# A change to a kernel

A Trainium2 kernel in raw Bass. Each change is traced through the code before it is run; then its result is given, and at the end why.

## The inputs

The reference program's inputs, by name, type and shape:

~~~text
x: float32 [4, 256, 256]
ctx_512: float32 [4, 256, 64]
g_xattn: float32 [2]
g_ffn: float32 [2]
L0_xattn_Wq: float32 [64, 64]
L0_xattn_Wk: float32 [64, 64]
L0_xattn_gamma_raw: float32 []
L0_ffn_gate_w: float32 [64, 256]
L0_ffn_w13: float32 [64, 256, 256]
L0_ffn_w2: float32 [64, 256, 128]
L1_xattn_Wq: float32 [256, 256]
L1_xattn_Wkv_expand: float32 [512, 64]
L1_xattn_Wout: float32 [256, 256]
L1_ffn_gate_w: float32 [8, 256]
L1_ffn_w_gate: float32 [8, 128, 256]
L1_ffn_w_up: float32 [8, 128, 256]
L1_ffn_w_down: float32 [8, 256, 128]
L1_ffn_sh_gate: float32 [256, 256]
L1_ffn_sh_up: float32 [256, 256]
L1_ffn_sh_down: float32 [256, 256]
L1_ffn_se_gate_w: float32 [1, 256]
~~~

## The kernel

This version passes the check below. Parts that the changes do not touch are left out, as marked.

~~~python
from contextlib import ExitStack
import concourse.bass as bass
from concourse import mybir
F32 = mybir.dt.float32
BF16 = mybir.dt.bfloat16
I32 = mybir.dt.int32
F32R = mybir.dt.float32r
ACT = mybir.ActivationFunctionType
ALU = mybir.AluOpType
AX = mybir.AxisListType
ds = bass.ds
P = 128
B, N, D = 4, 256, 256
DC = 64
T = B * N
TT = T // P
BT = N // P
KC = D // P
E0, TOP0 = 64, 8
I0 = 128
CAP = 192
SP_ = CAP // 2
SLOTS = E0 * CAP
# ... lines 24 to 29 left out
NH, HD = 16, 16
HP = 32
HG, GH = NH * HP // P, P // HP
HS = 64
UNITS = NH * HS // P
# ... lines 35 to 40 left out
LOWEST = -3.0e38
POW_AT = 2
SIM_SCALE = 1.0 / 16.0
HEAD_SCALE = HD ** -0.5
# ... lines 45 to 47 left out
    def done(self, ins):
        self.n += 1
        ins.then_inc(self.sem, 1)
    def wait(self, behind=0):
        self.eng.wait_ge(self.sem, self.n - behind)
# ... lines 53 to 56 left out
def gated_block(nc, xs, ys, x, ctxT, raw, wqk0, gate0, wexp, wq1, wk1, wv1, wo1, gate1, wgu1, wd1, spread, cf, cb, out):
    with ExitStack() as ctx:
        def sb(name, shape, dt=F32):
            return ctx.enter_context(nc.sbuf_tensor(name, shape, dt))
        def sem(name):
            return ctx.enter_context(nc.semaphore(name))
# ... lines 63 to 69 left out
        WO1 = sb("WO1", [P, KC, D])
        GATE1 = sb("GATE1", [P, KC, E1 + 1])
        with ExitStack() as early:
            WGU1 = early.enter_context(nc.sbuf_tensor("WGU1", [P, NF, KC, 2, P], F32))
        PP = sb("PP", [P, 2 * GH, N + P])
        XH = sb("XH", [P, KC, N], F32R)
        XL = sb("XL", [P, KC, N], F32R)
        XB3 = sb("XB3", [P, KC * N])
# ... lines 78 to 88 stand in the diff
        MOE = sb("MOE", [P, TT, D])
        K8 = sb("K8", [P, TT, TOP0])
        IDX = sb("IDX", [P, TT, TOP0], I32)
        W8 = sb("W8", [P, TT, TOP0])
        with ExitStack() as early:
            def sb_early(name, shape):
                return early.enter_context(nc.sbuf_tensor(name, shape, F32))
            XNT = sb_early("XNT", [P, KC, T])
# ... lines 97 to 99 left out
            C0M = sb_early("C0M", [P, TT, E0])
            C0X = sb_early("C0X", [P, TT, E0])
            WR = sb_early("WR", [P, RING, 3 * D])
            XE = sb_early("XE", [SP_, XRING, 2, D])
            XTE = sb_early("XTE", [P, 2, KC, CAP])
            SGE = sb_early("SGE", [P, 2, CAP])
            HE = sb_early("HE", [P, 2, CAP])
            OE = sb_early("OE", [SP_, 3, 2, D])
# ... lines 108 to 114 stand in the diff
        WGL = sb("WGL", [P, NF, KC, 2, P], F32R)
        QK = sb("QK", [P, 2, N])
        SIM = sb("SIM", [P, BT, N])
        TH = sb("TH", [P, BT, N])
        WORK = sb("WORK", [P, BT, N])
        TOP = sb("TOP", [P, BT, 8])
        AM = sb("AM", [P, BT, N])
        BASE = sb("BASE", [P, BT, N])
# ... lines 123 to 145 left out
        ODD = GB[:, 1, 0:6, :].rearrange("p (s k) n -> p s (k n)", s=3).rearrange("p s (t n) -> p s t n", t=BT)
        SIMS, THS, BASES = ((first[:, :, :], ODD[:, i, :, :]) for i, first in enumerate((SIM, TH, BASE)))
        CTB = sb("CTB", [DC, N])
        X2, X3, FA, OUT, SG1, H1, XR = BASE, SIM, TH, WORK, AM, XW, QK
        XN3 = EQ.rearrange("p j e -> p (j e)").rearrange("p (t d) -> p t d", t=BT)
        XF = X[:, :, :].rearrange("p t d -> p (t d)")
        OS = XF[:, 0:HG * N].rearrange("p (g n) -> p g n", g=HG)
        ONT = XF[:, HG * N:HG * N + BT * D].rearrange("p (t d) -> p t d", t=BT)
# ... lines 154 to 161 stand in the diff
        TP = sb("TP", [P, BT, 8])
        T8 = sb("T8", [P, BT, 8])
        EG = sb("EG", [P, BT, 16])
        ZP = sb("ZP", [P, 1])
        CM = sb("CM", [P, BT, E1 + 1])
        GS = sb("GS", [P, BT, 8])
        PS = ctx.enter_context(nc.psum_tensor("PS", [P, 8, 512], F32))
        def bank(i, **dims):
            shape = PS[:, i, :]
            return shape
        psQK = PS[:, 0, :].rearrange("p (a n) -> p a n", a=2)
        psS = PS[:, 1, :].rearrange("p (a n) -> p a n", a=2)
        psT = PS[:, 2, :].rearrange("p (a n) -> p a n", a=2)
        psX = PS[:, 3, :].rearrange("p (a n) -> p a n", a=2)
        psL = PS[:, 4, 0:BT * E0].rearrange("p (a n) -> p a n", a=BT)
        psR = PS[:, 5, 0:BT * E0].rearrange("p (a n) -> p a n", a=BT)
        psN = PS[:, 6, 0:E0]
        psXE = [PS[:, i, 0:KC * CAP].rearrange("p (k n) -> p k n", k=KC) for i in range(2)]
        psGE = [PS[:, 2 + i, 0:2 * CAP].rearrange("p (a n) -> p a n", a=2) for i in range(2)]
        psOE = [PS[0:SP_, 4 + i, :].rearrange("p (r n) -> p r n", r=2) for i in range(2)]
        psKc = PS[:, 3, :].rearrange("p (a n) -> p a n", a=2)
        psQc = PS[:, 4, :].rearrange("p (a n) -> p a n", a=2)
# ... lines 184 to 190 stand in the diff
        psNT = PS[:, 2, :].rearrange("p (a n) -> p a n", a=2)
        psY = psV = psX2 = psX3 = PS[:, 4, :].rearrange("p (a n) -> p a n", a=2)
        psG = PS[:, 4, 0:BT * (E1 + 1)].rearrange("p (a n) -> p a n", a=BT)
        psGU = PS[:, 5:7, :].rearrange("p s (a n) -> p s a n", a=2)
        psW = PS[:, 7, :].rearrange("p (a n) -> p a n", a=2)
        names = """loaded_ctx loaded_x loaded_raw loaded_gate0 loaded_l1 tanh_done scalars_done
            projected qk_copied scores_done sim_copied th_ready masked summed xn_ready xn_flipped
            xnt_copied logits_done max_ready exp_done dve_scalar dve_mix act_mix x1_kept
            stats_ready rs_ready coef_ready base_ready var_ready rsx_ready half_set eps_added
# ... lines 200 to 206 stand in the diff
        w_loaded = [sem(f"w_loaded{i}") for i in range(2)]
        wr_loaded = [sem(f"wr_loaded{i}") for i in range(RING)]
        xe_loaded = [sem(f"xe_loaded{i}") for i in range(XRING)]
        oe_stored = [sem(f"oe_stored{i}") for i in range(3)]
        gathered = [[sem(f"gathered{i}_{j}") for j in range(TOP0)] for i in range(BT)]
        def expert_steps(eng, step, first, last):
            for e in first:
                step(0, e)
            with eng.Fori(0, (E0 - 4) // RING) as turn:
# ... lines 216 to 225 left out
        def _(sp):
            sp.dma_start(RAW[:, :], raw.to_broadcast([P, 5])).then_inc(S["loaded_raw"], 16)
            sp.dma_start(CT[:, :], ctxT).then_inc(S["loaded_ctx"], 16)
            sp.dma_start(WQK0[:, :, :], wqk0).then_inc(S["loaded_ctx"], 16)
            sp.dma_start(X[:, :, :], x.rearrange("(t p) d -> p t d", p=P)).then_inc(S["loaded_x"], 16)
            sp.dma_start(CF[:, :], cf).then_inc(S["loaded_gate0"], 16)
            sp.dma_start(GATE0[:, :, :], gate0).then_inc(S["loaded_gate0"], 16)
            sp.dma_start(CB[:, :, :], cb).then_inc(S["loaded_gate0"], 16)
            sp.wait_ge(S["zero_set"], 1)
            for i in range(SLOTS // (8 * P)):
                sp.dma_start(xs[i * 8 * P:(i + 1) * 8 * P, :].rearrange("(p r) d -> p (r d)", p=P), ZERO)\
                  .then_inc(S["zeroed"], 16)
            for dst, src in ((WQ1[:, :, :, :], wq1), (WK1[:, :, :], wk1), (WV1[:, :], wv1), (WO1[:, :, :], wo1),
                             (GATE1[:, :, :], gate1), (SPREADB[:, :, :, :], spread), (WGU1[:, :, :, :, :], wgu1), (WD1[:, :, :], wd1)):
                sp.dma_start(dst, src).then_inc(S["loaded_l1"], 16)
            for i in range(RING):
                sp.dma_start(WR[:, i, :], wexp[i * P:(i + 1) * P, :]).then_inc(wr_loaded[i], 16)
            def load_slots(turn, place):
                e = turn * RING + place
                sp.dma_start(XE[:, place % XRING, :, :], xs[ds(e * CAP, CAP), :].rearrange("(p r) d -> p r d", r=2))\
                  .then_inc(xe_loaded[place % XRING], 16)
            sp.wait_ge(S["scattered"], 16 * TT * TOP0)
            for e in range(XRING):
                load_slots(0, e)
            def step(turn, place):
                e = turn * RING + place
                fixed = isinstance(turn, int)
                if not fixed or e - 1 + XRING < E0:
                    sp.wait_ge(S["xt_flipped"], e)
                    load_slots(turn, place - 1 + XRING)
                if not fixed or 0 <= e - 2 < E0 - RING:
                    sp.wait_ge(S["oe_done"], e - 1)
                    sp.dma_start(WR[:, (place - 2) % RING, :], wexp[ds((e + (RING - 2)) * P, P), :])\
# ... lines 259 to 261 left out
            with sp.Fori(0, 4) as turn:
# ... lines 263 to 266 left out
            for i in range(3):
                sp.wait_ge(oe_stored[i], 16 * len(range(i, E0, 3)))
            sp.sem_inc(S["all_stored"], 1)
            sp.wait_ge(S["flag_ready"], 1)
            with sp.If(sp.value_load(FLAG[0:1, 0:1])):
                sp.wait_ge(S["he_done"], E0)
                for s in range(2):
                    sp.dma_start(WE[:, s, :], wexp[s * P:(s + 1) * P, :]).then_inc(w_loaded[s], 16)
                with sp.Fori(1, E0 // 2) as i:
# ... lines 276 to 284 stand in the diff
            nc.gpsimd.memset(ZERO, 0.0).then_inc(S["zero_set"], 1)
            nc.gpsimd.memset(MINUS_HALF[:, :], -0.5).then_inc(S["half_set"], 1)
            pool.wait_ge(S["half_set"], 1)
            pool.wait_ge(S["stats_ready"], 1)
            nc.gpsimd.tensor_scalar(RSX[:, :, 3:4], MVX[:, :, 1:2], EPS, None, ALU.add).then_inc(S["eps_added"], 1)
            pool.wait_ge(S["eps_added"], 1)
            nc.gpsimd.tensor_tensor(RSX[:, :, 0:1], RSX[:, :, 3:4], MINUS_HALF[:, :].unsqueeze(2), ALU.pow).then_inc(S["rsx_ready"], 1)
            nc.gpsimd.memset(VA[:, :, :, :], 0.0).then_inc(S["pool_set"], 1)
            pool.wait_ge(S["pool_set"], 1)
            nc.gpsimd.memset(VA[:, :, :, HD:HD + 1], 1.0).then_inc(S["pool_set"], 1)
# ... lines 295 to 297 left out
            def norm_scale(b):
# ... lines 299 to 301 left out
                nc.gpsimd.tensor_tensor(RS[:, :, 0:1], RS[:, :, 3:4], MINUS_HALF[:, 0:BT].unsqueeze(2), ALU.pow).then_inc(S["rs_ready"], 1)
            norm_scale(0)
            pool.wait_ge(S["zeroed"], 16 * (SLOTS // (8 * P)))
            for t in range(TT):
                pool.wait_ge(S["xn_ready"], t // BT + 1)
                pool.wait_ge(S["idx_ready"], t // BT + 1)
                for j in range(TOP0):
                    if t % BT == BT - 1 and j == POW_AT and t // BT + 1 < B:
# ... lines 310 to 314 left out
            nc.gpsimd.tensor_copy(CTB[:, :], CT[:, 0:N]).then_inc(S["e_ctx"], 1)
# ... lines 316 to 322 left out
            for b in range(B):
# ... lines 324 to 327 left out
                if b:
                    pool.wait_ge(S["e_v"], b)
                    nc.gpsimd.tensor_copy(CTB[:, :], CT[:, b * N:(b + 1) * N]).then_inc(S["e_ctx"], 1)
        @block.tensor
        def _(pe):
            mm = nc.tensor.matmul
            pe.wait_ge(S["loaded_ctx"], 32)
            def scores(b):
                pe.wait_ge(S["qk_copied"], b)
                for a in range(2):
                    last = mm(psQK[:, a, :], WQK0[:, a, :], CT[:, b * N:(b + 1) * N], start=True, stop=True)
# ... lines 339 to 341 left out
                for t in range(BT):
                    last = mm(psS[:, t, :], QK[:, 0, t * P:(t + 1) * P], QK[:, 1, :], start=True, stop=True)
                last.then_inc(S["scores_done"], 1)
            def mix(b):
                pe.wait_ge(S["base_ready"], b + 1)
                pe.wait_ge(S["x1_kept"], b)
                for t in range(BT):
                    mm(psT[:, t, :], ident, BASES[b % 2][:, t, :], start=True, stop=False)
                    if t == 0:
                        pe.wait_ge(S["masked"], b + 1)
                    mm(psT[:, t, :], ident, AM[:, t, :], start=False, stop=False)
                    for c in range(BT):
                        last = mm(psT[:, t, c * P:(c + 1) * P], AM[:, c, t * P:(t + 1) * P], ident, start=False, stop=(c == BT - 1))
                last.then_inc(S["summed"], 1)
            def logits(b):
                pe.wait_ge(S["xn_ready"], b + 1)
                pe.wait_ge(S["xnt_copied"], b)
                for k in range(KC):
                    for t in range(BT):
                        last = nc.tensor.transpose(psX[:, k, t * P:(t + 1) * P], XNA[:, b * BT + t, k * P:(k + 1) * P], ident)
# ... lines 362 to 365 left out
                for t in range(BT):
                    for k in range(KC):
                        last = mm(psL[:, t, :], XNT[:, k, (b * BT + t) * P:(b * BT + t + 1) * P], GATE0[:, k, :], start=(k == 0), stop=(k == KC - 1))
                last.then_inc(S["logits_done"], 1)
            def ranks(b):
                pe.wait_ge(S["mask_ready"], b + 1)
                pe.wait_ge(S["idx_ready"], b)
                for t in range(BT):
                    n = b * BT + t
                    for m in range(n):
                        mm(psR[:, t, :], onesb, MB[:, m, :], start=(m == 0), stop=False)
                    last = mm(psR[:, t, :], before, MB[:, n, :], start=(n == 0), stop=True)
# ... lines 378 to 381 left out
            for b in range(B):
# ... lines 383 to 385 left out
                if b + 2 < B:
                    scores(b + 2)
            for n in range(TT):
                last = mm(psN, onesb, MB[:, n, :], start=(n == 0), stop=(n == TT - 1))
            last.then_inc(S["counted"], 1)
            def flip(turn, place):
# ... lines 392 to 395 left out
                for k in range(KC):
                    for r in range(2):
                        last = nc.tensor.transpose(psXE[place % 2][:, k, r * SP_:(r + 1) * SP_],
                                                   XE[:, place % XRING, r, k * P:(k + 1) * P], ident[0:SP_, 0:SP_])
                last.then_inc(S["xt_flipped"], 1)
            def gate_up(turn, place):
# ... lines 402 to 407 left out
                for a in range(2):
                    for k in range(KC):
                        last = mm(psGE[place % 2][:, a, :], W13[:, k, a, :], XTE[:, place % 2, k, :], start=(k == 0), stop=(k == KC - 1))
                last.then_inc(S["gue_done"], 1)
            def down_slots(turn, place):
# ... lines 413 to 416 left out
                for r in range(2):
                    last = mm(psOE[place % 2][:, r, :], HE[:, place % 2, r * SP_:(r + 1) * SP_], WR[:, place % RING, 2 * D:3 * D],
# ... lines 419 to 429 left out
            def all_tokens():
                with pe.Fori(0, E0 // 2) as i:
                    for s in range(2):
# ... lines 433 to 435 left out
                        for q in range(2):
                            pe.wait_ge(S["h_done"], (i * 2 + s) * 2 + q)
                            for a in range(2):
                                for k in range(KC):
                                    last = mm(PS[:, a, :], W13[:, k, a, :], XNT[:, k, q * 512:(q + 1) * 512],
# ... lines 441 to 443 left out
                            for t in range(4):
# ... lines 445 to 449 left out
                                mm(PS[:, 4 + t, 0:D], HH[:, q, t * P:(t + 1) * P], W2,
# ... lines 451 to 458 left out
            def spread(dst, part, which):
                for g in range(UNITS):
                    for i in range(2):
                        last = mm(dst[:, g, :], SPREAD[:, which + i, g % (UNITS // KC), :], part[:, i, g // (UNITS // KC), :],
                                  start=(i == 0), stop=(i == 1))
                return last
            def keys(b):
                pe.wait_ge(S["e_ctx"], b + 1)
                for m in range(KC):
                    last = mm(psKc[:, m, :], WK1[:, m, :], CTB[:, :], start=True, stop=True)
                last.then_inc(S["e_k"], 1)
            def spread_keys(b):
                pe.wait_ge(S["e_spread"], 1)
                pe.wait_ge(S["e_lo_k"], b + 1)
                spread(psK, KP, 0).then_inc(S["e_k_spread"], 1)
            def values(b):
                for t in range(BT):
                    last = mm(psV[:, t, :], CTB[:, t * P:(t + 1) * P], WV1[:, :], start=True, stop=True)
                last.then_inc(S["e_v"], 1)
            def down(f, c):
                pe.wait_ge(S["e_h"], f * NF + c + 1)
                pe.wait_ge(S["e_acc"], f * NF + c)
                for t in range(BT):
                    last = mm(psW[:, t, :], H1[:, c % 2, t * P:(t + 1) * P], WD1[:, c, :], start=True, stop=True)
                last.then_inc(S["e_down"], 1)
            def chunk(f, c):
                if c == 0:
                    pe.wait_ge(S["e_xl"], f + 1)
                if c >= 2:
                    pe.wait_ge(S["e_h"], f * NF + c - 1)
                for a in range(2):
                    for k in range(KC):
                        dst = psGU[:, c % 2, a, :]
                        mm(dst, WGH[:, c, k, a, :], XH[:, k, :], start=(k == 0), stop=False)
                        mm(dst, WGH[:, c, k, a, :], XL[:, k, :], start=False, stop=False)
                        last = mm(dst, WGL[:, c, k, a, :], XH[:, k, :], start=False, stop=(k == KC - 1))
# ... lines 495 to 500 stand in the diff
                        chunk(f, c)
                fill(0)
                pe.wait_ge(S["e_xn"], b + 1)
                pe.wait_ge(S["e_va"], b + 1)
                pe.wait_ge(S["e_gmax"], b)
                for k in range(KC):
                    for t in range(BT):
                        last = nc.tensor.transpose(psX2[:, k, t * P:(t + 1) * P], XN[:, t, k * P:(k + 1) * P], ident)
                last.then_inc(S["e_flip"], 1)
                fill(1)
                pe.wait_ge(S["e_xt"], b + 1)
                for m in range(KC):
                    for k in range(KC):
                        last = mm(psQc[:, m, :], WQ1[:, k, m, :], XB[:, k, :], start=(k == 0), stop=(k == KC - 1))
                last.then_inc(S["e_q"], 1)
                fill(2)
                pe.wait_ge(S["e_ks"], b + 1)
                pe.wait_ge(S["e_lo_q"], b + 1)
                spread(psQ, QP, 2).then_inc(S["e_q_spread"], 1)
                fill(3)
                pe.wait_ge(S["e_qs"], b * 4 + 4)
                for u in range(UNITS):
                    if u >= 2:
# ... lines 524 to 543 stand in the diff
                        for j in range(GH):
                            last = mm(psO[j * HP:(j + 1) * HP, g, c * P:N], VA[:, c, g * GH + j, :],
# ... lines 546 to 560 stand in the diff
                fill(8)
                pe.wait_ge(S["e_os"], b + 1)
                for t in range(BT):
                    for g in range(HG):
                        last = nc.tensor.transpose(PS[:, t, g * P:(g + 1) * P], OS[:, g, t * P:(t + 1) * P], ident)
                last.then_inc(S["e_ot"], 1)
                fill(9)
                pe.wait_ge(S["e_ont"], (b + 1) * BT)
                for k in range(KC):
                    for t in range(BT):
                        last = nc.tensor.transpose(psNT[:, k, t * P:(t + 1) * P], ONT[:, t, k * P:(k + 1) * P], ident)
# ... lines 572 to 575 left out
                for t in range(BT):
                    for k in range(KC):
                        last = mm(psY[:, t, :], ON[:, k, t * P:(t + 1) * P], WO1[:, k, :], start=(k == 0), stop=(k == KC - 1))
                last.then_inc(S["e_y"], 1)
                if ahead:
                    keys(b + 1)
                    pe.wait_ge(S["e_x3"], b + 1)
                    values(b + 1)
                    spread_keys(b + 1)
                    pe.wait_ge(S["e_va"], b + 2)
                pe.wait_ge(S["e_xn3"], b + 1)
                for k in range(KC):
                    for t in range(BT):
                        last = nc.tensor.transpose(psX3[:, k, t * P:(t + 1) * P], XN3[:, t, k * P:(k + 1) * P], ident)
                last.then_inc(S["e_flip3"], 1)
                pe.wait_ge(S["e_xt3"], b + 1)
                for t in range(BT):
                    for k in range(KC):
                        last = mm(psG[:, t, :], XB3[:, k * N + t * P:k * N + (t + 1) * P], GATE1[:, k, :], start=(k == 0), stop=(k == KC - 1))
# ... lines 595 to 598 left out
            pe.wait_ge(S["e_zeros"], 1)
            turn(0, None, True)
            pe.wait_ge(S["e_wl"], 2)
            with pe.Fori(0, B - 2) as f:
                turn(f + 1, f, True)
            turn(B - 1, B - 2, False)
            for c in range(NF):
                chunk(B - 1, c)
            down(B - 1, NF - 1)
        @block.scalar
        def _(act):
            A = nc.scalar
            act.wait_ge(S["loaded_raw"], 16)
            A.activation(SC[:, 0:1], RAW[:, 0:1], ACT.Tanh, scale=0.5).then_inc(S["tanh_done"], 1)
            A.activation(SC[:, 1:5], RAW[:, 1:5], ACT.Tanh).then_inc(S["tanh_done"], 1)
            def scores(b):
                act.wait_ge(S["projected"], b + 1)
                A.copy(QK[:, :, :], psQK).then_inc(S["qk_copied"], 1)
# ... lines 617 to 619 left out
                A.mul(SIMS[b % 2], psS, SIM_SCALE).then_inc(S["sim_copied"], 1)
                act.wait_ge(S["sim_copied"], b + 1)
                A.activation(THS[b % 2], SIMS[b % 2], ACT.Tanh, scale=0.5).then_inc(S["act_mix"], 1)
                act.wait_ge(S["act_mix"], b + 1)
                act.wait_ge(S["scalars_done"], 1)
                A.activation(THS[b % 2], THS[b % 2], ACT.Identity, scale=SC[:, 5:6], bias=SC[:, 5:6]).then_inc(S["th_ready"], 1)
            def base(b):
# ... lines 627 to 629 left out
                for t in range(BT):
                    n = b * BT + t
                    last = A.activation(BASES[b % 2][:, t, :], X[:, n, :], ACT.Identity, scale=RSX[:, n, 1:2], bias=RSX[:, n, 2:3])
# ... lines 633 to 637 left out
            for b in range(B):
                act.wait_ge(S["summed"], b + 1)
                A.copy(X1[:, b * BT:(b + 1) * BT, :], psT).then_inc(S["x1_kept"], 1)
                act.wait_ge(S["xn_flipped"], b + 1)
                A.copy(XNT[:, :, b * N:(b + 1) * N], psX).then_inc(S["xnt_copied"], 1)
                act.wait_ge(S["mask_ready"], b + 1)
                for t in range(BT):
                    n = b * BT + t
                    last = A.activation(C0[:, n, :], psL[:, t, :], ACT.Exp, bias=SM[:, n, 0:1], accum_out=SM[:, n, 1:2])
                last.then_inc(S["exp_done"], 1)
                if b + 2 < B:
                    scores(b + 2)
                    base(b + 2)
            A.preload_act_table(ACT.Silu)
            def copy_flipped(turn, place):
# ... lines 653 to 656 left out
                A.copy(XTE[:, place % 2, :, :], psXE[place % 2]).then_inc(S["xt_copied"], 1)
            def step(turn, place):
# ... lines 659 to 664 left out
                A.activation(SGE[:, place % 2, :], psGE[place % 2][:, 0, :], ACT.Silu).then_inc(S["silue_done"], 1)
                if place >= 2:
                    store_slots(turn, place - 2)
            def store_slots(turn, place):
                e = turn * RING + place
                act.wait_ge(S["oe_copied"], e + 1)
                act.dma_start(ys[ds(e * CAP, CAP), :].rearrange("(p r) d -> p r d", r=2), OE[:, place % 3, :, :])\
# ... lines 672 to 676 left out
            def all_tokens():
                with act.Fori(0, E0) as e:
                    for q in range(2):
# ... lines 680 to 682 left out
                        A.activation(SG[:, q, :], PS[:, 0, :], ACT.Silu).then_inc(S["silu_done"], 1)
# ... lines 684 to 686 left out
            act.wait_ge(S["loaded_l1"], 16 * 8)
            act.wait_ge(S["all_stored"], 1)
            act.wait_ge(S["general_done"], 1)
            A.copy(SPREAD[:, :, :, :], SPREADB[:, :, :, :]).then_inc(S["e_spread"], 1)
            def keys_values(b):
                act.wait_ge(S["e_k"], b + 1)
                A.copy(KP[:, 0, :, :], psKc).then_inc(S["e_hi_k"], 1)
                act.wait_ge(S["e_v"], b + 1)
# ... lines 695 to 706 stand in the diff
                        chunk(f, c)
                fill(0)
                act.wait_ge(S["e_flip"], b + 1)
                A.copy(XB[:, :, :], psX2).then_inc(S["e_xt"], 1)
                A.copy(XR[:, :, :], X2[:, :, :]).then_inc(S["e_xr"], 1)
                fill(1)
                act.wait_ge(S["e_q"], b + 1)
                A.copy(QP[:, 0, :, :], psQc).then_inc(S["e_hi_q"], 1)
                fill(2)
                act.wait_ge(S["e_q_spread"], b + 1)
# ... lines 717 to 726 stand in the diff
                for h in range(NH):
                    act.wait_ge(S["e_s2"], b * NH + h + 1)
                    if h >= 2 * GH:
                        act.wait_ge(S["e_av"], b * HG + h // GH - 1)
                    A.activation(PP[:, h % (2 * GH), :], ps2[:, h % 3, 0:N + P], ACT.Exp, scale=HEAD_SCALE).then_inc(S["e_exp"], 1)
                act.wait_ge(S["e_av"], (b + 1) * HG)
                A.copy(OS[:, :, :], psO).then_inc(S["e_os"], 1)
                fill(8)
                fill(9)
                act.wait_ge(S["e_nt"], b + 1)
                A.copy(ON[:, :, :], psNT).then_inc(S["e_on"], 1)
# ... lines 738 to 741 left out
                A.copy(XB3[:, :], PS[:, 4, :]).then_inc(S["e_xt3"], 1)
                act.wait_ge(S["e_xt3"], b + 1)
                A.copy(XH.rearrange("p k n -> p (k n)"), XB3[:, :]).then_inc(S["e_xh"], 1)
                act.wait_ge(S["e_gmax"], b + 1)
                for t in range(BT):
                    A.activation(EG[:, t, 0:E1], G14[:, t, 0:E1], ACT.Exp, bias=GS[:, t, 0:1])
                A.activation(EG[:, :, E1:E1 + 1], GS[:, :, 2:3], ACT.Exp, scale=-1.0)
                for t in range(BT):
                    last = A.activation(EG[:, t, E1 + 1:E1 + 2], TP[:, t, 1:2], ACT.Exp, bias=GS[:, t, 0:1])
# ... lines 751 to 757 stand in the diff
            turn(0, None, True)
            with act.Fori(0, B - 2) as f:
                turn(f + 1, f, True)
            turn(B - 1, B - 2, False)
            for c in range(NF):
                chunk(B - 1, c)
        @block.vector
        def _(dve):
# ... lines 766 to 777 left out
            def norm_stats(st, src, ST, MV, RS):
                tiles = ST.shape[1]
                for t in range(tiles):
                    st.done(V.bn_stats(ST[:, t, :], src(t)))
# ... lines 782 to 797 left out
            def norm(st, src, dst):
                norm_stats(st, lambda t: src[:, t, :], ST, MV, RS)
                for t in range(BT):
                    last = V.tensor_scalar(dst[:, t, :], src[:, t, :], MV[:, t, 0:1], RS[:, t, 0:1], ALU.subtract, ALU.mult)
                return last
            st = Steps(dve, S["dve_mix"])
            def top_rounds(b, first, last):
                for r in range(first, last):
                    src = SIMS[b % 2] if r == 0 else WORK
                    for t in range(BT):
                        if r:
                            st.wait(1)
                        st.done(V.max(TOP[:, t, :], src[:, t, :]))
                    if r < ROUNDS - 1:
                        for t in range(BT):
                            st.wait(1)
                            st.done(V.match_replace(WORK[:, t, :], TOP[:, t, :], src[:, t, :], LOWEST))
# ... lines 815 to 853 left out
            def mix_norm(b):
                dve.wait_ge(S["var_ready"], b + 1)
                dve.wait_ge(S["rs_ready"], b + 1)
                for t in range(BT):
                    last = V.tensor_scalar(XNA[:, b * BT + t, :], X1[:, b * BT + t, :], MV[:, t, 0:1], RS[:, t, 0:1], ALU.subtract, ALU.mult)
# ... lines 859 to 871 left out
            def place(b):
# ... lines 873 to 875 left out
                st.done(V.tensor_scalar(OV[:, :, :], psR, float(CAP), None, ALU.is_ge))
                st.done(V.tensor_tensor(keys, psR, slot_base, ALU.add))
# ... lines 878 to 892 left out
            for b in range(B):
                mask(b)
                ahead = b + 1 < B
# ... lines 896 to 915 left out
            V.tensor_scalar(FLAG[:, :], FM[:, :], float(CAP), None, ALU.is_gt).then_inc(S["flag_ready"], 1)
            dve.wait_ge(S["exp_done"], B)
# ... lines 918 to 920 left out
            st.done(V.tensor_tensor(C0[:, :, :], C0[:, :, :], SM[:, :, 2:3].to_broadcast([P, TT, E0]), ALU.mult))
# ... lines 922 to 924 left out
            st.done(V.tensor_tensor(C0M[:, :, :], C0[:, :, :], C0X[:, :, :], ALU.subtract))
            for t in range(TT):
                st.wait()
                st.done(V.tensor_tensor(EQ[:, :, :], KEY[:, t:t + 1, :].to_broadcast([P, TOP0, E0]),
                                        K8[:, t, :].unsqueeze(2).to_broadcast([P, TOP0, E0]), ALU.is_equal))
                st.wait()
                st.done(V.tensor_tensor(EQ[:, :, :], EQ[:, :, :], C0M[:, t:t + 1, :].to_broadcast([P, TOP0, E0]), ALU.mult))
# ... lines 932 to 950 left out
            def all_tokens():
                dve.wait_ge(S["pool_set"], 5)
                with dve.Fori(0, E0) as e:
                    for q in range(2):
# ... lines 955 to 957 left out
                        V.tensor_tensor(HH[:, q, :], SG[:, q, :], PS[:, 1, :], ALU.mult).then_inc(S["h_done"], 1)
                        for t in range(4):
                            n = q * 4 + t
                            dve.wait_ge(S["o_done"], e * TT + n + 1)
                            V.scalar_tensor_tensor(MOE[:, n, :], PS[:, 4 + t, 0:D], C0X[:, n, ds(e, 1)], MOE[:, n, :],
                                                   ALU.mult, ALU.add).then_inc(S["o_used"], 1)
                dve.wait_ge(S["o_used"], E0 * TT)
            with dve.If(dve.value_load(FLAG[0:1, 0:1])):
                all_tokens()
            dve.sem_inc(S["general_done"], 1)
# ... lines 968 to 975 stand in the diff
            def low_weights(first):
                part = slice(first, first + NF // 2)
                dve.wait_ge(S["e_wh"], 1)
                V.tensor_tensor(WGL[:, part, :, :, :].rearrange("p c k a n -> p (c k a n)"), WGU1[:, part, :, :, :].rearrange("p c k a n -> p (c k a n)"),
                                WGH[:, part, :, :, :].rearrange("p c k a n -> p (c k a n)").bitcast(F32), ALU.subtract).then_inc(S["e_wl"], 1)
            def combine(st, b, t):
                for j in range(TOP0):
                    dve.wait_ge(gathered[t][j], (b + 1) * 16)
# ... lines 984 to 991 left out
            def enter(st, b):
# ... lines 993 to 995 left out
                norm(st, X2, XN).then_inc(S["e_xn"], 1)
            def split_keys(b):
                dve.wait_ge(S["e_hi_k"], b + 1)
                V.tensor_tensor(KP[:, 1, :, :], psKc, KP[:, 0, :, :].bitcast(F32), ALU.subtract).then_inc(S["e_lo_k"], 1)
# ... lines 1000 to 1033 left out
            def weights(st, b):
# ... lines 1035 to 1037 left out
                st.done(V.tensor_tensor(G14R[:, :, 0:E1], G14[:, :, 0:E1], G14R[:, :, 0:E1], ALU.not_equal))
                dve.wait_ge(S["e_gexp"], b + 1)
                st.done(V.tensor_scalar(EG[:, :, E1:E1 + 2], EG[:, :, E1:E1 + 2], 1.0, None, ALU.add))
                st.wait()
                st.done(V.reciprocal(EG[:, :, E1 + 2:E1 + 4], EG[:, :, E1:E1 + 2]))
                st.wait()
                st.done(V.tensor_copy(CM[:, :, E1:E1 + 1], EG[:, :, E1 + 2:E1 + 3]))
                for t in range(BT):
# ... lines 1046 to 1051 stand in the diff
                        chunk(f, c)
                fill(0)
                if f is not None:
                    weights(st, f)
                fill(1)
                if f is None:
                    low_weights(0)
                dve.wait_ge(S["e_hi_q"], b + 1)
                V.tensor_tensor(QP[:, 1, :, :], psQc, QP[:, 0, :, :].bitcast(F32), ALU.subtract).then_inc(S["e_lo_q"], 1)
                fill(2)
                if f is None:
                    low_weights(NF // 2)
                    dve.wait_ge(S["e_zeros"], 1)
                dve.wait_ge(S["e_q_spread"], b + 1)
                for j in range(2):
                    r, g = slice(j * HS, (j + 1) * HS), slice(UNITS // 2, UNITS)
                    V.tensor_copy(QS[r, g, j, :], psQ[r, g, :]).then_inc(S["e_qs"], 1)
                fill(3)
                for u in range(UNITS):
                    dve.wait_ge(S["e_s1"], b * UNITS + u + 1)
                    for t in range(BT):
                        last = V.tensor_reduce(NM[:, t, u * 2:(u + 1) * 2], ps1[:, u % 2, :, t * P:t * P + (t + 1) * P],
                                               AX.X, ALU.max, negate=True)
# ... lines 1075 to 1084 stand in the diff
                    dve.wait_ge(S["e_xr"], b + 1)
                    for t in range(BT):
                        combine(st, b + 1, t)
                    enter(st, b + 1)
                fill(8)
                dve.wait_ge(S["e_ot"], b + 1)
                st.done(V.reciprocal(RD[:, :, :], psOT[:, :, :, HD]))
                st.wait()
                for t in range(BT):
                    V.tensor_tensor(ONT[:, t, :].rearrange("p (h c) -> p h c", h=NH), psOT[:, t, :, 0:HD],
                                    RD[:, t, :].unsqueeze(2).to_broadcast([P, NH, HD]), ALU.mult).then_inc(S["e_ont"], 1)
                fill(9)
# ... lines 1097 to 1100 left out
                V.scalar_tensor_tensor(X3[:, :, :], psY, c_att1, XR[:, :, :], ALU.mult, ALU.add).then_inc(S["e_x3"], 1)
                if ahead:
                    split_keys(b + 1)
                dve.wait_ge(S["e_x3"], b + 1)
                norm(st, X3, XN3).then_inc(S["e_xn3"], 1)
                dve.wait_ge(S["e_xh"], b + 1)
                V.tensor_tensor(XL.rearrange("p k n -> p (k n)"), XB3[:, :], XH.rearrange("p k n -> p (k n)").bitcast(F32),
                                ALU.subtract).then_inc(S["e_xl"], 1)
# ... lines 1109 to 1115 left out
            with dve.Fori(0, B - 2) as f:
                turn(st, f + 1, f, True)
                st.end()
            turn(st, B - 1, B - 2, False)
            chunk(B - 1, 0)
            weights(st, B - 1)
            for c in range(1, NF):
                chunk(B - 1, c)
            leave(B - 1)
            st.end()
def kernel(**inputs):
    import ml_dtypes
    import numpy as np
    import concourse.bacc as bacc
    from concourse.bass_utils import run_bass_kernel_spmd
    def at(name):
        return np.asarray(inputs[name])
    def chunks(w):
        return w.reshape(-1, P, w.shape[-1]).transpose(1, 0, 2)
    w13, w2 = at("L0_ffn_w13"), at("L0_ffn_w2")
    w13T = w13.transpose(0, 2, 1).reshape(E0, KC, P, 2 * I0).transpose(0, 2, 1, 3).reshape(E0, P, KC * 2 * I0)
    wexp = np.concatenate([w13T, w2.transpose(0, 2, 1)], axis=2).reshape(E0 * P, 3 * D)
    wkv = at("L1_xattn_Wkv_expand").T
    gate = np.concatenate([at("L1_ffn_w_gate"), at("L1_ffn_sh_gate").reshape(2, P, D)])
    up = np.concatenate([at("L1_ffn_w_up"), at("L1_ffn_sh_up").reshape(2, P, D)])
    gu = np.stack([gate, up], axis=1)
    wgu = gu.reshape(NF, 2, P, KC, P).transpose(4, 0, 3, 1, 2)
# ... lines 1143 to 1152 stand in the diff
            for j in range(2):
# ... lines 1154 to 1165 stand in the diff
        "raw": raw,
        "wqk0": np.pad(np.stack([at("L0_xattn_Wq").T, at("L0_xattn_Wk").T], axis=1), ((0, 0), (0, 0), (0, P - DC))),
        "gate0": chunks(at("L0_ffn_gate_w").T),
        "wexp": wexp,
        "wq1": chunks(at("L1_xattn_Wq").T).reshape(P, KC, KC, P),
        "wk1": wkv[:, :D].reshape(DC, KC, P),
        "wv1": wkv[:, D:],
        "wo1": chunks(at("L1_xattn_Wout").T),
        "gate1": chunks(np.concatenate([at("L1_ffn_gate_w"), at("L1_ffn_se_gate_w")]).T),
# ... lines 1175 to 1177 left out
        "cf": cf,
        "cb": cb,
# ... lines 1180 to 1182 left out
    for name, a in ins.items():
        a = np.ascontiguousarray(a)
# ... lines 1185 to 1191 left out
    return r.results[0]["out_0"].reshape(B, N, D)
~~~

## The check

Each version is built for the chip and then run in the instruction-level simulator with its race detector on. The run must end, and the outputs must be finite and agree with the reference within bounds. A version can fail by a data race, a semaphore race, a deadlock, NaN or inf, wrong values, a read of memory that it has not written, or a refusal by the build. The simulator fills memory that was never written with NaN and refuses most reads of bytes that still belong to an earlier tile.

## Change 1, to the kernel above

~~~diff
--- before.py
+++ after.py
@@ -78,11 +78,12 @@
         PAST = sb("PAST", [P, NF * KC * 2 * P - 2 * GH * (N + P) - 3 * KC * N])
         WD1 = sb("WD1", [P, NF, D])
         SPREADB = sb("SPREADB", [P, 4, UNITS // KC, P], BF16)
-        CF = sb("CF", [P, P + NH + BT * E0])
-        ident, sel_head = CF[:, 0:P], CF[:, P:P + NH]
-        slot_base = CF[:, P + NH:].rearrange("p (t e) -> p t e", t=BT)
-        CB = sb("CB", [P, 5, P], BF16)
-        identb, mask_qk, mask_kq, before, onesb = (CB[:, i, :] for i in range(5))
+        CF = sb("CF", [P, P + 1 + BT * E0])
+        ident, one_rows = CF[:, 0:P], CF[:, P:P + 1]
+        slot_base = CF[:, P + 1:].rearrange("p (t e) -> p t e", t=BT)
+        CB = sb("CB", [P, 7, P], BF16)
+        identb, before, onesb = (CB[:, i, :] for i in range(3))
+        masks_qk, masks_kq = CB[:, 3:5, :], CB[:, 5:7, :]
         RAW = sb("RAW", [P, 5])
         SC = sb("SC", [P, 8])
         X1 = sb("X1", [P, TT, D])
@@ -108,7 +109,6 @@
         KP = sb("KP", [P, 2, KC, N], F32R)
         QP = sb("QP", [P, 2, KC, N], F32R)
         SPREAD = sb("SPREAD", [P, 4, UNITS // KC, P], F32R)
-        SEL = sb("SEL", [P, NH, P], F32R)
         KS = sb("KS", [P, UNITS, N], F32R)
         QS = sb("QS", [P, UNITS, 2, N], F32R)
         WGH = sb("WGH", [P, NF, KC, 2, P], F32R)
@@ -154,8 +154,8 @@
         ON = XF[:, HG * N + BT * D:].rearrange("p (k n) -> p k n", k=KC)
         VA = sb("VA", [P, BT, NH, HP])
         NM = sb("NM", [P, BT, NH])
-        NMP = sb("NMP", [P, BT, 2, NH], F32R)
-        MT = sb("MT", [P, N], F32R)
+        NMP = sb("NMP", [P, 2, BT, 2, 2, UNITS // 2], F32R)
+        MT = sb("MT", [NH, 2, N], F32R)
         RD = sb("RD", [P, BT, NH])
         G14 = sb("G14", [P, BT, 16])
         G14R = sb("G14R", [P, BT, 16])
@@ -184,7 +184,7 @@
         psK = PS[:, 0:4, :].rearrange("p b (g n) -> p (b g) n", g=2)
         psQ = psK
         ps1 = PS[:, 0:4, :].rearrange("p (s h) c -> p s h c", s=2)
-        psM = PS[0:2 * NH, 0, 0:N]
+        psM = PS[0:NH, 4, :].rearrange("p (i n) -> p i n", i=2)
         ps2 = PS[:, 0:3, :]
         psO = PS[:, 3:5, :].rearrange("p b (g n) -> p (b g) n", g=2)
         psOT = PS[:, 0:2, :].rearrange("p t (h c) -> p t h c", h=NH)
@@ -200,7 +200,7 @@
             gu_done silu_done h_done o_done o_used
             zero_set zeroed mask_ready ranked idx_ready scattered counted flag_ready w8_ready
             all_stored general_done gb_used xt_flipped xt_copied gue_done silue_done he_done oe_done oe_copied dve_w8
-            e_ctx e_spread e_wh e_wl e_zeros e_xh e_xl e_va e_xr e_x3 e_xn e_flip e_xt e_k e_v e_q e_hi_k e_hi_q e_lo_k e_lo_q e_k_spread e_q_spread e_ks e_qs e_s1 e_max e_nm e_flipmax e_mt
+            e_ctx e_spread e_wh e_wl e_zeros e_xh e_xl e_va e_xr e_x3 e_xn e_flip e_xt e_k e_v e_q e_hi_k e_hi_q e_lo_k e_lo_q e_k_spread e_q_spread e_ks e_qs e_s1 e_max e_nm e_flipmax e_mt e_rows
             e_set e_s2 e_exp e_av e_os e_ot e_ont e_nt e_on e_y e_xn3 e_flip3 e_xt3 e_gate e_gmax e_gexp
             e_gu e_silu e_h e_down e_acc e_out dve_l1 pool_set stored""".split()
         S = {n: sem(n) for n in names}
@@ -276,9 +276,22 @@
                     for s in range(2):
                         sp.wait_ge(S["o_done"], (i * 2 + s - 1) * TT)
                         sp.dma_start(WE[:, s, :], wexp[ds(i * (2 * P) + s * P, P), :]).then_inc(w_loaded[s], 16)
-            with sp.Fori(0, B) as b:
+            def maxima_rows(b):
+                for i in range(2):
+                    sp.wait_ge(S["e_mt"], b * 2 + i + 1)
+                    us = slice(i * UNITS // 2, (i + 1) * UNITS // 2)
+                    for j in range(2):
+                        for a in range(2):
+                            row, src = j * HS + 3 * HD + a, (a * 2 + j) * (UNITS // 2)
+                            sp.dma_start(QS[row:row + 1, us, j, :].bitcast(F32), MT[src:src + UNITS // 2, i, :].bitcast(F32)).then_inc(S["e_rows"], 16)
+            def store(b):
                 sp.wait_ge(S["e_out"], b + 1)
                 sp.dma_start(out[ds(b * N, N), :].rearrange("(t p) d -> p t d", p=P), OUT[:, :, :]).then_inc(S["stored"], 16)
+            maxima_rows(0)
+            with sp.Fori(0, B - 1) as f:
+                maxima_rows(f + 1)
+                store(f)
+            store(B - 1)
             sp.wait_ge(S["stored"], 16 * B)
         @block.gpsimd
         def _(pool):
@@ -495,6 +508,14 @@
                 last.then_inc(S["e_gu"], 1)
                 if c:
                     down(f, c - 1)
+            def diagonal(dst):
+                return dst.rearrange("p (i n) -> p i n", n=P)[:, 0:3:2, :]
+            def flip_maxima(b, i):
+                pe.wait_ge(S["e_nm"], b * 2 + i + 1)
+                for t in range(BT):
+                    last = nc.tensor.transpose(psM[:, i, t * P:(t + 1) * P],
+                                               NMP[:, i, t, :, :, :].rearrange("p a j u -> p (a j u)").bitcast(F32), ident)
+                last.then_inc(S["e_flipmax"], 1)
             def turn(b, f, ahead):
                 def fill(c):
                     if f is not None:
@@ -524,20 +545,18 @@
                         pe.wait_ge(S["e_max"], b * UNITS + u - 1)
                     for j in range(2):
                         for t in range(BT):
-                            dst = ps1[:, u % 2, j, t * P:t * P + (t + 1) * P]
-                            mm(dst, QS[:, u, j, t * P:(t + 1) * P], KS[:, u, 0:(t + 1) * P], start=True, stop=False)
-                            last = mm(dst[:, t * P:(t + 1) * P], identb, mask_qk, start=False, stop=True)
+                            mm(ps1[:, u % 2, j, t * P:t * P + (t + 1) * P], QS[:, u, j, t * P:(t + 1) * P], KS[:, u, 0:(t + 1) * P],
+                               start=(t == 0), stop=False)
+                    for j in range(2):
+                        last = mm(diagonal(ps1[:, u % 2, j, :]), identb, masks_qk, start=False, stop=True)
                     last.then_inc(S["e_s1"], 1)
                     if u in (2, 5):
                         fill(4 + u // 3)
+                    if u == 5:
+                        flip_maxima(b, 0)
                 fill(6)
-                pe.wait_ge(S["e_nm"], b + 1)
-                for t in range(BT):
-                    last = nc.tensor.transpose(psM[:, t * P:(t + 1) * P],
-                                               NMP[:, t, :, :].rearrange("p a h -> p (a h)").bitcast(F32), ident)
-                last.then_inc(S["e_flipmax"], 1)
+                flip_maxima(b, 1)
                 fill(7)
-                pe.wait_ge(S["e_mt"], b + 1)
                 def average(g):
                     pe.wait_ge(S["e_exp"], b * NH + (g + 1) * GH)
                     for c in range(BT):
@@ -546,15 +565,14 @@
                                       PP[:, g % 2 * GH + j, c * N:N + c * P], start=(c == 0), stop=(c == BT - 1))
                     last.then_inc(S["e_av"], 1)
                 for h in range(NH):
+                    if h % (NH // 2) == 0:
+                        pe.wait_ge(S["e_rows"], b * 128 + (h // (NH // 2) + 1) * 64)
                     if h >= 3:
                         pe.wait_ge(S["e_exp"], b * NH + h - 2)
                     dst, u, j = ps2[:, h % 3, :], h // 2, h % 2
                     mm(dst[:, 0:N], KS[:, u, 0:P], QS[:, u, j, :], start=True, stop=False)
-                    mm(dst[:, 0:N], SEL[:, h, :], MT[:, :], start=False, stop=False)
-                    mm(dst[:, 0:P], identb, mask_kq, start=False, stop=True)
-                    mm(dst[:, N:N + P], KS[:, u, P:N], QS[:, u, j, P:N], start=True, stop=False)
-                    mm(dst[:, N:N + P], SEL[:, h, :], MT[:, P:N], start=False, stop=False)
-                    mm(dst[:, N:N + P], identb, mask_kq, start=False, stop=True).then_inc(S["e_s2"], 1)
+                    mm(dst[:, N:N + P], KS[:, u, P:N], QS[:, u, j, P:N], start=False, stop=False)
+                    mm(diagonal(dst), identb, masks_kq, start=False, stop=True).then_inc(S["e_s2"], 1)
                     if h >= GH and h % GH == 1:
                         average(h // GH - 1)
                 average(HG - 1)
@@ -695,12 +713,15 @@
                 A.copy(VA[:, :, :, 0:HD], psV.rearrange("p t (h c) -> p t h c", h=NH)).then_inc(S["e_va"], 1)
             def spread_keys(b):
                 act.wait_ge(S["e_k_spread"], b + 1)
-                A.copy(KS[:, :, :], psK).then_inc(S["e_ks"], 1)
+                A.activation(KS[:, :, :], psK, ACT.Identity, bias=one_rows).then_inc(S["e_ks"], 1)
             def chunk(f, c):
                 act.wait_ge(S["e_gu"], f * NF + c + 1)
                 if c >= 2:
                     act.wait_ge(S["e_h"], f * NF + c - 1)
                 A.activation(SG1[:, c % 2, :], psGU[:, c % 2, 0, :], ACT.Silu).then_inc(S["e_silu"], 1)
+            def copy_maxima(b, i):
+                act.wait_ge(S["e_flipmax"], b * 2 + i + 1)
+                A.copy(MT[:, i, :], psM[:, i, :]).then_inc(S["e_mt"], 1)
             def turn(b, f, ahead):
                 def fill(c):
                     if f is not None:
@@ -717,10 +738,11 @@
                 for j in range(2):
                     r, g = slice(j * HS, (j + 1) * HS), slice(0, UNITS // 2)
                     A.copy(QS[r, g, j, :], psQ[r, g, :]).then_inc(S["e_qs"], 1)
-                for c in range(3, 7):
+                for c in range(3, 6):
                     fill(c)
-                act.wait_ge(S["e_flipmax"], b + 1)
-                A.copy(MT[0:2 * NH, :], psM).then_inc(S["e_mt"], 1)
+                copy_maxima(b, 0)
+                fill(6)
+                copy_maxima(b, 1)
                 fill(7)
                 if f is None:
                     act.wait_ge(S["e_wl"], 2)
@@ -751,7 +773,6 @@
                 last.then_inc(S["e_gexp"], 1)
             keys_values(0)
             act.wait_ge(S["e_set"], 1)
-            A.copy(SEL[:, :, :], sel_head.unsqueeze(2).to_broadcast([P, NH, P]))
             spread_keys(0)
             A.copy(QS.rearrange("p g j n -> p (g j n)"), ZP[:, 0:1].to_broadcast([P, UNITS * 2 * N])).then_inc(S["e_zeros"], 1)
             A.copy(WGH[:, :, :, :, :], WGU1[:, :, :, :, :]).then_inc(S["e_wh"], 1)
@@ -968,8 +989,6 @@
             dve.wait_ge(S["pool_set"], 5)
             st = Steps(dve, S["dve_l1"])
             st.done(V.memset(ZP[:, :], 0.0))
-            st.wait()
-            st.done(V.tensor_copy(MT[:, :], ZP[:, 0:1].to_broadcast([P, N])))
             st.end()
             dve.sem_inc(S["e_set"], 1)
             dve.wait_ge(S["all_stored"], 1)
@@ -1046,6 +1065,15 @@
                     st.done(V.scalar_tensor_tensor(CM[:, t, 0:E1], EG[:, t, 0:E1], EG[:, t, E1 + 3:E1 + 4], G14R[:, t, 0:E1],
                                                    ALU.mult, ALU.mult))
                 st.wait()
+            def split_maxima(st, b, i):
+                dve.wait_ge(S["e_max"], b * UNITS + (i + 1) * (UNITS // 2))
+                heads = NM[:, :, i * (NH // 2):(i + 1) * (NH // 2)].rearrange("p t (u j) -> p t j u", j=2)
+                for t in range(BT):
+                    st.done(V.tensor_copy(NMP[:, i, t, 0, :, :], heads[:, t, :, :]))
+                st.wait()
+                for t in range(BT):
+                    last = V.tensor_tensor(NMP[:, i, t, 1, :, :], heads[:, t, :, :], NMP[:, i, t, 0, :, :].bitcast(F32), ALU.subtract)
+                last.then_inc(S["e_nm"], 1)
             def turn(st, b, f, ahead):
                 def fill(c):
                     if f is not None:
@@ -1075,10 +1103,9 @@
                     last.then_inc(S["e_max"], 1)
                     if u in (2, 5):
                         fill(4 + u // 3)
-                dve.wait_ge(S["e_max"], (b + 1) * UNITS)
-                st.done(V.tensor_copy(NMP[:, :, 0, :], NM[:, :, :]))
-                st.wait()
-                V.tensor_tensor(NMP[:, :, 1, :], NM[:, :, :], NMP[:, :, 0, :].bitcast(F32), ALU.subtract).then_inc(S["e_nm"], 1)
+                    if u == 4:
+                        split_maxima(st, b, 0)
+                split_maxima(st, b, 1)
                 fill(6)
                 fill(7)
                 if ahead:
@@ -1143,10 +1170,10 @@
     down = np.concatenate([at("L1_ffn_w_down").transpose(0, 2, 1), at("L1_ffn_sh_down").T.reshape(2, P, D)])
     raw = np.concatenate([at("L0_xattn_gamma_raw").reshape(1), at("g_xattn"), at("g_ffn")])[None, :]
     row, col = np.arange(P)[:, None], np.arange(P)[None, :]
-    cf = np.zeros((P, P + NH + BT * E0), np.float32)
+    cf = np.zeros((P, P + 1 + BT * E0), np.float32)
     cf[:, 0:P] = np.eye(P)
-    cf[:, P:P + NH] = (row == col[:, :NH]) | (row == NH + col[:, :NH])
-    cf[:, P + NH:] = np.tile(np.arange(E0) * CAP + 1, BT)
+    cf[:, P:P + 1] = (row % HS == 3 * HD) | (row % HS == 3 * HD + 1)
+    cf[:, P + 1:] = np.tile(np.arange(E0) * CAP + 1, BT)
     spread = np.zeros((P, 4, UNITS // KC, P), ml_dtypes.bfloat16)
     for i, rows in enumerate(((0, 2), (1,), (0, 1), (2,))):
         for g in range(UNITS // KC):
@@ -1154,12 +1181,13 @@
                 for r in rows:
                     for d in range(HD):
                         spread[(g * 2 + j) * HD + d, i, g, j * HS + r * HD + d] = 1.0
-    cb = np.zeros((P, 5, P), ml_dtypes.bfloat16)
+    cb = np.zeros((P, 7, P), ml_dtypes.bfloat16)
     cb[:, 0] = np.eye(P)
-    cb[:, 1] = np.where(col > row, -1.0e38, 0.0)
-    cb[:, 2] = np.where(row > col, -1.0e38, 0.0)
-    cb[:, 3] = row < col
-    cb[:, 4] = 1.0
+    cb[:, 1] = row < col
+    cb[:, 2] = 1.0
+    for i in range(2):
+        cb[:, 3 + i] = np.where(col > row, -1.0e38, 0.0)
+        cb[:, 5 + i] = np.where(row > col, -1.0e38, 0.0)
     ins = {
         "x": at("x").reshape(T, D),
         "ctxT": at("ctx_512").reshape(T, DC).T,
~~~

### Trace

1. Hunks in diff order:
- CF narrows to P+1+BT*E0, with `one_rows` as a [P,1] column. CB grows to 7 planes, with doubled masks.
- SEL is removed. NMP becomes [P,2,2,2,2,4] and MT becomes [16,2,256].
- `psM` moves from bank 0 to bank 4, partitions 0-15, two halves of 256 columns.
- Semaphore `e_rows` is added.
- SP gains `maxima_rows`: 4 DMAs per half, MT into QS rows. The store loop is re-ordered.
- PE gains `diagonal` and `flip_maxima(b, i)`. The S1 and S2 groups are re-flagged, and waits on `e_rows` are added.
- ACT gives KS a bias and splits the MT copy in two. SEL's fill is removed.
- DVE drops MT's zero fill and gains `split_maxima`.
- The host changes cf and cb.

2. Constants. UNITS = 16*64/128 = 8, HS = 64, HD = 16. `cf[:, P:P+1]` is 1 on rows 48, 49, 112 and 113. `row = j*HS + 3*HD + a` gives 48, 49 for j=0 and 112, 113 for j=1. The spread matrices fill only r = 0..2, which is rows 0-47 of each half, so psK and psQ are zero at rows 48 and 49. KS therefore holds 1 there through `bias=one_rows`, and QS holds 0 until the DMA. Scores S1 are unchanged by the ones.

3. NMP order. `"p a j u -> p (a j u)"` is 2*2*4 = 16 columns, so the transpose gives 16 partitions with row a*8 + j*4 + u. The DMA's `src = (a*2+j)*4` takes rows src..src+3, matching u of half i. Each source has 4*256 elements and the destination [1,4,256] has the same count. The shapes differ by a leading 1, and no printed line shows whether the builder minds. Nothing here contradicts the values.

4. MT's lost zero fill: is any unwritten row read? MT now has 16 partitions, all written by `A.copy(MT[:, i, :], psM[:, i, :])`, and the DMAs read just those. SEL has no remaining reader in the printed lines. The zero fill is not needed.

5. PSUM flags, S1. For u and j, `ps1[:, u%2, j, :]` is one bank. t=0 writes columns 0-127 with start=True. t=1 writes 128-383 with start=False. By the Trainium skill's PSUM page the first start clears the whole bank's bits for the quadrants written, so t=1 overwrites. `diagonal` picks blocks 0 and 2, columns 0-127 and 256-383; the latter is key block 1 for query block 1. The mask lands rightly. S2 has 0-255 started and 256-383 overwriting, with masks on blocks 0 and 2, again the two diagonal blocks.

6. Do the DMAs overwrite QS while S1 reads it? Half 0 covers u = 0..3. `split_maxima(st, b, 0)` waits `e_max >= 8b+4`, and each `e_max` follows `e_s1` of that u. The chain e_nm, transpose, e_flipmax, e_mt and SP follows. S1 of u 0..3 has ended by then. Half 1 waits for `e_max >= 8b+8`. The QS writes by ACT and DVE precede S1 by `e_qs`. Closed.

7. Deadlock? PE runs `flip_maxima(b,0)` at u=5, after that unit's S1. DVE splits after its u=4 reduction, which needs only `e_s1` of u=4. ACT copies after fill(5). The chunk inside fill(5) does not need `e_mt`. SP's order is rows(0), then rows(f+1), store(f), and finally store(3). Rows(f+1) arise in the middle of turn f+1, and the output of f is stored before the next trip. No printed line makes maxima of f+1 need store(f). No cycle appears.

8. Bank 4 across the halves. ACT's `copy_maxima(b, 0)` reads psM half 0, then PE's `flip_maxima(b, 1)` writes half 1 of the same bank, partitions 0-15. PE waits only `e_nm >= 2b+2`, a DVE chain; nothing there waits `e_mt >= 2b+1`. In turn 0 fill is empty. PE runs S1 of u=6 and 7 between, and DVE reduces them, so in time the short copy very probably ends first, yet no semaphore states it. The bytes differ (columns 0-255 against 256-511), but the skill says any two engines on one bank and quadrant collide. This is a possible conflict by bank. It is not an overlap of bytes.

9. MT and NMP reuse. `copy_maxima(b+1, 0)` overwrites MT half 0. ACT has waited `e_s2` for heads 8..15 of b, and PE issued those after `e_rows >= 128b+128`, the full count, so the DMA reads have ended. NMP of b+1 is written after the same chain through later work. Closed by the full count at h=8.

10. The count `e_rows`. SP issues in turn b:
- `wait_ge(S["e_mt"], b*2+1)`, then 4 DMAs of +16;
- `wait_ge(S["e_mt"], b*2+2)`, then 4 more of +16, on the same semaphore.

PE waits `b*128 + 64` at h=0 and `b*128 + 128` at h=8. With b=0, 64 is meant as "half 0 landed". Can the second four add before the first four end? SP itself never waits on `e_rows`. The second batch needs e_mt = 2, which comes from ACT after PE's `flip_maxima(0,1)`. PE reaches its wait for 64 only after issuing that flip and fill(7), so its wait cannot hold the second batch back.

11. The first four can thus be incomplete while the second four run. The DMA page says two DMAs in flight on one semaphore can let a wait pass early, since each engine posts its own +1. It also says completion is not FIFO per issuing engine. These destinations have outer sizes of 1 or 4, so few engines take part and most of the 16 arrives at once from the sequencer. For example, with 3 DMAs of half 0 landed (48), the last at 15, and one from half 1's immediate part, the sum reaches 64 while a row of QS is still old. `mm(dst[:, 0:N], KS[:, u, 0:P], QS[:, u, j, :]` at h=0 would then read rows 48 or 49 unfinished. The wait for 64 can be met by different increments, in every turn. The wait for 128 is total and sound, and it also bounds turn b+1.

12. Do the other DMA semaphores work by this pattern? `gathered[t][j]`, `xe_loaded[...]` and `wr_loaded[...]` are one per slot; `loaded_l1` and `zeroed` are waited at their totals. `e_rows` is the only printed one waited at a midway count with later increments free to start.

13. Space and legality. SEL (16*128*4 = 8 KiB) goes and MT's row doubles to 2 KiB, so the sum falls. DMA goes SBUF to SBUF with both sides bitcast to F32, so there is no cast. The bias is an fp32 [P,1] operand. The transposes take 128x16 fp32 into PSUM. No refusal follows from the printed lines.

14. Weighing. Values, flags and deadlock close. Two ordering gaps stand: the bank 4 pair of step 8, with disjoint columns and long separation in time, and the midway wait of steps 10-11, which no line orders in any turn. The bank pair comes a little earlier, but it depends on judging order by bank. The ambiguous wait is structural. The forecast is a semaphore race on `e_rows`, with a bank 4 conflict report as the nearest alternative.

Verdict before the run: it fails with a semaphore race (chance of passing: 10 in 100).

### Result

The version failed with a data race.

~~~text
PsumBankConflict: PSUM bank conflict (core 0): PE WRITE(PS) and the earlier Activation READ(PS) both use PSUM bank 4, partitions 0-31, and nothing orders them: the earlier instruction is Activation instruction #246 and engine PE is only synchronized with Activation instructions through #245.
Prior Instruction I-3252 : ACT TensorCopy wait:S[e_flipmax]>=1 out=[dt.float32r@MT_set:[[512, 16], [1, 256]]] in=[dt.float32@PS_set+2048:[[4096, 16], [1, 256]]]  update:S[e_mt]++1
Current Instruction I-1659 :  PE Matmult wait:S[e_nm]>=2 out=[dt.float32@PS_set+2304:[[4096, 16], [1, 128]]] in=[dt.float32@CF_set:[[257, 128], [1, 128]], dt.float32@NMP_set+32:[[64, 128], [1, 16]]] start_tensor_calc=True stop_tensor_calc=True is_transpose=True tile_size=(128, 32) tile_position=(0, 0) 
Prior Instruction Traceback:
  File
~~~

## Trying a fix

Step 8 found this bank pair: PE's half 1 transpose (I-1659, `e_nm>=2`, column 256) has no wait for Activation #246 (I-3252, half 0 copy, `e_mt++1`); PE knows Activation only through #245. `flip_maxima` must supply the `e_mt` wait. Steps 10-11's early `e_rows` wait needs SP to order its batches.

~~~diff
--- before.py
+++ after.py
@@ -280,4 +280,5 @@
                 for i in range(2):
                     sp.wait_ge(S["e_mt"], b * 2 + i + 1)
+                    sp.wait_ge(S["e_rows"], b * 128 + i * 64)
                     us = slice(i * UNITS // 2, (i + 1) * UNITS // 2)
                     for j in range(2):
@@ -513,4 +514,5 @@
             def flip_maxima(b, i):
                 pe.wait_ge(S["e_nm"], b * 2 + i + 1)
+                pe.wait_ge(S["e_mt"], b * 2 + i)
                 for t in range(BT):
                     last = nc.tensor.transpose(psM[:, i, t * P:(t + 1) * P],
~~~

PE now starts the half 1 transpose only after ACT has read half 0. ACT reaches that copy after fill(5), whose products PE has already issued, so no cycle forms. SP starts the second four DMAs only at `b * 128 + 64`, so PE's midway wait counts half 0 alone. No semaphore or space is added. The remaining risk is a hidden fault later: the one-row DMA writes, the regrouped S2 flags, or a left-out line. Chance of passing: 85 in 100.

The patched version passed the check.

The pass confirms that the two added waits order the bank 4 pair and the `e_rows` batches without a deadlock; the patched version was not run on a chip. PE's wait on `e_mt` cures the reported fault. SP's wait on `e_rows` was not tested on its own, so its need is not proven by the run. It gives up the overlap of the two DMA batches, which one semaphore per half, waited at its full count, would keep.

## Why change 1 failed

The deciding rule is in the message and in the Trainium skill's PSUM page: two engines need an order by bank and 32-partition quadrant, whatever the columns. `e_nm` comes from DVE and does not supply it. Before the change, both transposes preceded one copy of `psM`, and PE waited `e_mt` at `b + 1` before it wrote bank 0, where `psM` then lay, again.

On a chip, an overlap in time would raise `PSUM_COLLISION` and may spoil the maxima read, as the page states. Whether the two meet in time was not run. S1 of u=6 and 7 lies between them, so it is a possible harm rather than a certain one.

The trace in hindsight. Step 14 went wrong, in ranking. Step 8 had found the exact pair and the missing wait ("no semaphore states it"). It then weighed "in time the short copy very probably ends first", and step 14 added "it depends on judging order by bank".

Step 8 had already cited the bank rule, so the doubt was unfounded. The check is on ordering, so likely timing does not close it. Step 14 also admitted that "The bank pair comes a little earlier". In turn 0, PE issues `flip_maxima(b, 1)` before its first wait on `e_rows`, so the printed order put the bank fault first.

Steps 10 and 11 name a second fault: the second half's DMAs can help to meet the wait for 64. In the patched version SP waits for the first four, so the later increments are ordered after those that PE counts, which is safe. Whether the detector would have reported it is not run.

To carry over. When a PSUM result is split into halves of one bank on the same 32-partition quadrant, check that some chain of waits orders one engine's write of the second half against the other engine's read of the first, one way or the other. Disjoint columns and a long gap in time do not supply that order.
